# A change to a kernel

A Trainium2 kernel in raw Bass. Each change is traced through the code before it is run; then its result is given, and at the end why.

## The inputs

From the reference program:

~~~python
kernel_name = 'mk_conv_attn_hybrid_d2_conv_nhwc256_r2_eed214'
~~~

The reference program's inputs, by name, type and shape:

~~~text
x: float32 [4, 48, 48, 128]
L0_conv_sin: float32 [48, 48, 16]
L0_conv_cos: float32 [48, 48, 16]
L0_conv_mask: float32 [8, 2304, 2304]
L0_conv_Wq: float32 [128, 128]
L0_conv_bq: float32 [128]
L0_conv_Wk: float32 [128, 128]
L0_conv_bk: float32 [128]
L0_conv_Wv: float32 [128, 128]
L0_conv_bv: float32 [128]
L0_conv_dw_w: float32 [5, 5, 1, 128]
L0_conv_dw_b: float32 [128]
L0_conv_Wo: float32 [128, 128]
L0_conv_bo: float32 [128]
L1_attn_Wq: float32 [128, 128]
L1_attn_bq: float32 [128]
L1_attn_Wk: float32 [128, 128]
L1_attn_bk: float32 [128]
L1_attn_Wv: float32 [128, 128]
L1_attn_bv: float32 [128]
L1_ffn_Wr: float32 [128, 8]
L1_ffn_br: float32 [8]
L1_ffn_W1: float32 [8, 128, 256]
L1_ffn_b1: float32 [8, 256]
L1_ffn_W2: float32 [8, 256, 128]
L1_ffn_b2: float32 [8, 128]
L1_ffn_gamma: float32 [128]
L1_ffn_beta: float32 [128]
~~~

## The kernel

This version passes the check below. Parts that the changes do not touch are left out, as marked.

~~~python
from contextlib import ExitStack
import numpy as np
import concourse.bass as bass
from concourse import mybir
F32 = mybir.dt.float32
BF16 = mybir.dt.bfloat16
ALU = mybir.AluOpType
ACT = mybir.ActivationFunctionType
AX = mybir.AxisListType
P = 128
B, H, W, C = 4, 48, 48, 128
N = H * W
HEADS = 8
D = C // HEADS
TILES = N // P
HT = TILES // 2
GB = 3
GW = GB * P
NG = TILES // GB
CH = 2 * GW
NCH = N // CH
BANK = 512
GROUP = 4
PAD = 2
WP = W + 2 * PAD
# ... lines 26 to 28 left out
PIECES = TILES // 2
PIECE = -(-HALF_OUT // PIECES)
# ... lines 31 to 37 left out
FH = FF // P
# ... lines 39 to 41 left out
def sem_maker(nc, ctx, prefix):
    return lambda name: ctx.enter_context(nc.semaphore(f"{prefix}_{name}"))
def buffers(nc, ctx, prefix):
    def sb(name, shape, dt=F32):
        return ctx.enter_context(nc.sbuf_tensor(f"{prefix}_{name}", shape, dt))
    def ps(name, shape):
        return ctx.enter_context(nc.psum_tensor(f"{prefix}_{name}", shape, F32))
    return sb, ps
def alone(engine):
    engine.nop(nofuse=True)
def cols(b, g):
    return slice(g * b, (g + 1) * b)
def layer0_front(nc, a, s, ident, taps, conv_bias):
    with ExitStack() as ctx:
        sb, ps = buffers(nc, ctx, "f")
        sem = sem_maker(nc, ctx, "f")
        X = sb("X", [P, TILES, C])
# ... lines 59 to 68 left out
        V = sb("V", [P, HEADS, TILES, D])
        vpad = sb("vpad", [P, IMAGE_IN])
        weights = sb("weights", [P, 5, C])
        rows = sb("rows", [1, 6, C])
        biases = sb("biases", [P, 6])
        bv_all = sb("bv_all", [P, GB, C])
        ones = sb("ones", [1, P])
        eps = sb("eps", [P, 1])
        average = sb("average", [P, P])
        taps_row = sb("taps_row", [TAPS, C])
        stats = sb("stats", [P, NG, 6])
        mv = sb("mv", [P, 2])
# ... lines 81 to 83 left out
        sd = sb("sd", [P, 1])
        rstd = sb("rstd", [P, 1])
# ... lines 86 to 90 left out
        x_in = sem("x_in")
        constants = sem("constants")
        prep = sem("prep")
# ... lines 94 to 97 left out
        small_taken = sem("small_taken")
# ... lines 99 to 103 left out
        var_ready = sem("var_ready")
        sd_ready = sem("sd_ready")
# ... lines 106 to 136 left out
                sp.dma_start(X[:, cols(HT, half), :], s["x_tiles"][0][:, cols(HT, half), :]).then_inc(x_in, 16)
# ... lines 138 to 151 left out
                    sp.dma_start(X[:, cols(HT, half), :], s["x_tiles"][b + 1][:, cols(HT, half), :]).then_inc(x_in, 16)
# ... lines 153 to 259 left out
        def _(dve):
# ... lines 261 to 290 left out
            with dve.Fori(0, B) as b:
# ... lines 292 to 317 left out
                for g in range(NG):
# ... lines 319 to 321 left out
                    bias = bv_all[:, :, :].rearrange("p t (h d) -> p t h d", h=HEADS)
# ... lines 323 to 335 left out
def layer0_core(nc, a, s, ident, taps, conv_bias):
    with ExitStack() as ctx:
        sb, ps = buffers(nc, ctx, "c")
        sem = sem_maker(nc, ctx, "c")
# ... lines 340 to 342 left out
        S = sb("S", [P, B, N])
        part_max = sb("part_max", [P, B, NCH])
        row_max = sb("row_max", [P, B])
        PT = sb("PT", [P, 2, TILES, P])
        V_next = sb("V_next", [P, B * TILES, D])
        V = sb("V", [P, B * TILES, 2 * D])
        O = sb("O", [P, 2, B, P])
        vpad = sb("vpad", [P, 2 * HALF_IN])
        conv = sb("conv", [P, 2 * PIECE * PIECES])
        Sps = ps("Sps", [P, 2, 2, BANK])
        Tps = ps("Tps", [P, 3, BANK])
        Ops = ps("Ops", [P, B, P])
        k_in, v_in, tile_in = sem("k_in"), sem("v_in"), sem("tile_in")
        v_ones, v_placed = sem("v_ones"), sem("v_placed")
        s_ready, s_taken = sem("s_ready"), sem("s_taken")
        max_ready, shifted = sem("max_ready"), sem("shifted")
        t_ready, exp_done, pt_used = sem("t_ready"), sem("exp_done"), sem("pt_used")
        o_taken, o_stored = sem("o_taken"), sem("o_stored")
# ... lines 361 to 366 left out
        S_SLOTS, T_SLOTS, PT_SLOTS, O_SLOTS = 2, 3, 2, 1
        block = ctx.enter_context(nc.Block())
        @block.sync
        def _(sp):
# ... lines 371 to 376 left out
            def load_half(h):
                sp.dma_start(vpad[:, bass.ds((h % 2) * HALF_IN, HALF_IN)],
                             s["vpad_load"][h // 2][:, bass.ds((h % 2) * HALF_OUT, HALF_IN)]).then_inc(vpad_in, 16)
# ... lines 380 to 390 left out
            def store_tile(it):
# ... lines 392 to 394 left out
                h, qt = it // TILES, it % TILES
# ... lines 396 to 398 left out
            def step(it):
                sp.wait_ge(tile_in, 32 * (it + 2))
                sp.wait_ge(s_taken, IC * (it + 1) + S_SLOTS)
                load_tile(it + 2)
                store_tile(it)
# ... lines 404 to 480 left out
        def _(dve):
            dve.sem_inc(s_taken, S_SLOTS)
            dve.sem_inc(conv_stored, 16)
            with dve.Fori(0, ITERS // 2) as ip:
                h, piece = ip // PIECES, ip % PIECES
                def conv_tap(tap):
# ... lines 487 to 493 left out
                    dst = conv[:, bass.ds((h % 2) * (PIECE * PIECES) + piece * PIECE, PIECE)]
                    if tap == 0:
                        dve.tensor_scalar(dst, window, taps[:, 0:1], conv_bias[:, :], ALU.mult, ALU.add).then_inc(conv_step, 1)
                    else:
                        dve.scalar_tensor_tensor(out=dst, in0=window, scalar=taps[:, tap:tap + 1], in1=dst,
                                                 op0=ALU.mult, op1=ALU.add).then_inc(conv_step, 1)
                for t in range(2):
                    it = ip * 2 + t
                    for b in range(B):
                        for c in range(NCH):
# ... lines 504 to 506 left out
                            if c == 0:
                                dve.wait_ge(t_ready, IG * it + NG * (b + 1))
                            dve.wait_ge(s_ready, 2 * IC * ip + n + 1)
                            alone(dve)
                            dve.tensor_tensor_reduce(
# ... lines 512 to 515 left out
                                accum_out=part_max[:, b, c:c + 1]).then_inc(s_taken, 1)
                            if c < NCH - 1:
                                conv_tap(n)
                        dve.wait_ge(s_taken, 2 * IC * ip + n + 1 + S_SLOTS)
                        dve.tensor_reduce(row_max[:, b:b + 1], part_max[:, b, :], AX.X, ALU.max).then_inc(max_ready, 1)
# ... lines 521 to 523 left out
        def _(pe):
            pe.sem_inc(t_ready, IG)
            pe.sem_inc(pt_used, PT_SLOTS)
            def scores(it, t, b, c):
                if b == 0 and c == 0:
                    pe.wait_ge(tile_in, 32 * (it + 1))
                    pe.wait_ge(k_in, 48 * (it // TILES + 1))
                n = IC * t + NCH * b + c
                pe.wait_ge(s_taken, IC * it + NCH * b + c + 1)
                for k in range(2):
                    start = ((it // TILES) % 2) * (B * N) + (b * N + c * CH + k * GW)
                    last = pe.matmul(Sps[:, n % S_SLOTS, k, 0:GW], Q[:, t, b, :], K[:, bass.ds(start, GW)],
                                     start=True, stop=True)
                last.then_inc(s_ready, 1)
            def transposes(it, b, g):
# ... lines 539 to 542 left out
                for k in range(GB):
                    last = pe.transpose(Tps[:, g % T_SLOTS, cols(P, k)], S[:, b, cols(P, g * GB + k)], ident[:, :])
                last.then_inc(t_ready, 1)
            def values(it, b, c):
                if b == 0 and c == 0:
                    pe.wait_ge(o_taken, it)
                    pe.wait_ge(v_placed, it // TILES + 1)
                pe.wait_ge(exp_done, IG * it + NG * b + 2 * (c + 1) + T_SLOTS)
                for kt in range(2 * GB * c, 2 * GB * (c + 1)):
                    j = kt % COLS
                    last = pe.matmul(Ops[32 * j:32 * (j + 1), b, :], V[:, b * TILES + kt, :], PT[:, b % 2, kt, :],
                                     start=kt < COLS, stop=kt >= TILES - COLS)
                if c == NCH - 1:
                    last.then_inc(pt_used, 1)
            def iteration(it, t, start=False, end=False):
                for b in range(B):
                    for c in range(NCH):
                        if b + 2 < B:
                            scores(it, t, b + 2, c)
                        elif not end:
                            scores(it + 1, 1 - t, b + 2 - B, c)
                        transposes(it, b, 2 * c)
                        transposes(it, b, 2 * c + 1)
                        if c:
                            values(it, b, c - 1)
                        elif b:
                            values(it, b - 1, NCH - 1)
                        elif not start:
                            values(it - 1, B - 1, NCH - 1)
            for b in range(2):
                for c in range(NCH):
                    scores(0, 0, b, c)
            iteration(0, 0, start=True)
            iteration(1, 1)
            with pe.Fori(1, ITERS // 2 - 1) as ip:
                iteration(ip * 2, 0)
                iteration(ip * 2 + 1, 1)
            iteration(ITERS - 2, 0)
            iteration(ITERS - 1, 1, end=True)
            values(ITERS - 1, B - 1, NCH - 1)
def layer1_attention(nc, a, s, ident, x1):
    with ExitStack() as ctx:
# ... lines 585 to 601 stand in the diff
        weights = sb("weights", [P, 4, C])
        rows = sb("rows", [1, 4, C])
        biases = sb("biases", [P, 2])
        bo_all = sb("bo_all", [P, GB, C])
        bv_all = sb("bv_all", [P, GB, C])
        ones = sb("ones", [1, P])
        eps = sb("eps", [P, 1])
        stats = sb("stats", [P, TILES, 6])
        mv = sb("mv", [P, TILES, 2])
        sd = sb("sd", [P, TILES])
        rstd = sb("rstd", [P, TILES])
        part_max = sb("part_max", [P, 2, NCH])
        neg_max = sb("neg_max", [P, 2])
        total = sb("total", [P, 2])
        inv_total = sb("inv_total", [P, 2])
        Sps = ps("Sps", [P, 2, 2, BANK])
# ... lines 618 to 691 stand in the diff
            pe.wait_ge(constants, 2)
            for i in range(2):
                pe.matmul(Tps[:, 0, i:i + 1], rows[0:1, 1 + i, :], ones[0:1, 0:1], start=True, stop=True)
# ... lines 695 to 771 stand in the diff
                for k in range(GB):
# ... lines 773 to 867 stand in the diff
        sem = sem_maker(nc, ctx, "e")
        ln = sb("ln", [P, B * TILES, C])
        lnT = sb("lnT", [P, B, N])
        W1 = sb("W1", [P, E, FF])
        W2 = sb("W2", [P, E, FH * C])
        b1_rows = sb("b1_rows", [E * FH, P])
        b1 = sb("b1", [P, E, FH])
        b2 = sb("b2", [P, E, C])
        Wr = sb("Wr", [P, E])
        br = sb("br", [1, E])
        vectors = sb("vectors", [1, 2, C])
        gamma = sb("gamma", [P, 1, C])
        beta = sb("beta", [P, 1, C])
        ones = sb("ones", [P, P])
        eps = sb("eps", [P, 1])
        stats = sb("stats", [P, TILES, 6])
        mv = sb("mv", [P, TILES, 2])
        sd = sb("sd", [P, TILES])
        rstd = sb("rstd", [P, TILES])
        sums = sb("sums", [P, B, NG])
        means = sb("means", [P, B])
        r = sb("r", [B, 16, E])
        rc = sb("rc", [B, 16])
        greater = sb("greater", [B, E, 2 * E])
        choice = sb("choice", [B, 2 * TOPK, E])
# ... lines 893 to 898 left out
        hid = sb("hid", [P, 2, TOPK * FH, GW])
# ... lines 900 to 907 left out
        weights_in, constants, small_ready, small_taken = sem("weights_in"), sem("constants"), sem("small_ready"), sem("small_taken")
        ln_step, var_ready, sd_ready, ln_ready = sem("ln_step"), sem("var_ready"), sem("sd_ready"), sem("ln_ready")
        t_ready, t_taken = sem("t_ready"), sem("t_taken")
# ... lines 911 to 921 left out
        def _(sp):
# ... lines 923 to 925 left out
            sp.dma_start(b2[:, :, :], a["b2"].unsqueeze(0).to_broadcast([P, E, C])).then_inc(weights_in, 16)
# ... lines 927 to 930 left out
            with sp.Fori(0, B) as b:
                for half in range(2):
                    sp.wait_ge(out_ready, 2 * b + half + 1)
                    alone(sp)
                    sp.dma_start(out[b][:, cols(HT, half), :], ln[:, bass.ds(b * TILES + half * HT, HT), :]).then_inc(out_stored, 16)
            sp.wait_ge(out_stored, 32 * B)
        @block.gpsimd
        def _(pool):
            pool.memset(ones[:, :], 1.0).then_inc(constants, 1)
            pool.memset(eps[:, :], 1e-5).then_inc(constants, 1)
            pool.memset(greater[:, :, :], 0.0).then_inc(constants, 1)
            pool.wait_ge(small_taken, 3)
            with pool.Fori(0, B // 2) as bp:
                for t in range(2):
# ... lines 945 to 957 left out
                    for half in range(2):
                        pool.wait_ge(y_normed, 2 * b + half + 1)
                        alone(pool)
                        pool.tensor_tensor(tokens(ln, half), tokens(ln, half), everywhere(gamma[:, :, :]), ALU.mult).then_inc(scaled, 1)
                        pool.wait_ge(res_ready, b + 1)
                        pool.wait_ge(scaled, 2 * b + half + 1)
                        alone(pool)
                        pool.tensor_tensor(tokens(ln, half), tokens(ln, half), tokens(x1, half), ALU.add).then_inc(out_ready, 1)
        @block.scalar
        def _(act):
            act.sem_inc(t_taken, 2)
            act.sem_inc(h_taken, 4)
            with act.Fori(0, B) as b:
                act.wait_ge(var_ready, b + 1)
                act.activation(sd[:, :], mv[:, :, 1:2].rearrange("p t a -> p (t a)"), ACT.Sqrt, bias=eps[:, :]).then_inc(sd_ready, 1)
                for g in range(NG):
                    act.wait_ge(t_ready, NG * b + g + 1)
                    alone(act)
                    act.activation(lnT[:, bass.ds(b, 1), cols(GW, g)].rearrange("p a n -> p (a n)"), Rps[:, g % 2, 0:GW], ACT.Copy,
                                   accum_out=sums[:, bass.ds(b, 1), g:g + 1].rearrange("p a n -> p (a n)")).then_inc(t_taken, 1)
            act.wait_ge(route_dve, 2)
            act.activation(r[:, 1, :], r[:, 0, :], ACT.Exp, bias=rc[:, 0:1], accum_out=rc[:, 1:2]).then_inc(route_act, 1)
            act.wait_ge(route_dve, 9)
            act.activation(r[:, 6, :], r[:, 5, :], ACT.Exp, bias=rc[:, 3:4], accum_out=rc[:, 4:5]).then_inc(route_act, 1)
            act.wait_ge(route_dve, 17)
            act.activation(rc[:, 9:10], rc[:, 8:9], ACT.Exp).then_inc(route_act, 1)
            def gelu(b, g):
# ... lines 985 to 987 left out
                for i in range(HK):
                    act.wait_ge(h_ready, HK * n + i + 1)
                    act.activation(hid[:, g % 2, i, :], Hps[:, i, 0:GW], ACT.Gelu,
                                   bias=b1s[:, b % 2, i // FH, i % FH:i % FH + 1]).then_inc(h_taken, 1)
# ... lines 992 to 1057 left out
        def _(dve):
# ... lines 1059 to 1085 left out
            def step(instruction):
                steps[0] += 1
                instruction.then_inc(route_dve, 1)
                dve.wait_ge(route_dve, steps[0])
# ... lines 1090 to 1214 left out
    num = scratch("numerators", B * 4 * C * N)
    den = scratch("denominators", B * 4 * HEADS * N)
    inv = scratch("inverses", B * HEADS * N).rearrange("(b h n) -> b h n", b=B, h=HEADS)
    vpad = scratch("v_padded", B * C * IMAGE_IN).rearrange("(b c n) -> b c n", b=B, c=C)
    conv = scratch("conv_out", B * C * N)
    s = {
        "x_tiles": a["x"].rearrange("b h w c -> b (h w) c").rearrange("b (t p) c -> b p t c", p=P),
# ... lines 1222 to 1241 left out
        ident = ctx.enter_context(nc.sbuf_tensor("ident", [P, P], F32))
# ... lines 1243 to 1246 left out
        x1 = ctx.enter_context(nc.sbuf_tensor("x1", [P, B * TILES, C], F32))
# ... lines 1248 to 1269 left out
~~~

## The check

Each version is built for the chip and then run in the instruction-level simulator with its race detector on. The run must end, and the outputs must be finite and agree with the reference within bounds. A version can fail by a data race, a semaphore race, a deadlock, NaN or inf, wrong values, a read of memory that it has not written, or a refusal by the build. The simulator fills memory that was never written with NaN and refuses most reads of bytes that still belong to an earlier tile.

## Change 1, to the kernel above

~~~diff
--- before.py
+++ after.py
@@ -585,17 +585,18 @@
         sb, ps = buffers(nc, ctx, "l")
         sem = sem_maker(nc, ctx, "l")
         SEG = N // D
-        num = sb("num", [P, 4, N])
+        HN = N // 2
+        num = sb("num", [P, 4, HN])
         den = sb("den", [P, 4, SEG])
         den_sum = sb("den_sum", [P, SEG])
-        inv = sb("inv", [P, N])
+        z = sb("z", [P, N])
         conv = sb("conv", [P, N])
         xin = sb("xin", [P, TILES, C])
         ln = sb("ln", [P, TILES, C])
         lnT = sb("lnT", [P, N])
-        qT = sb("qT", [P, N])
-        kT = sb("kT", [P, N])
-        v = sb("v", [P, TILES, C])
+        qT = sb("qT", [P, 2 * N])
+        kT = sb("kT", [P, 2 * N])
+        v = sb("v", [P, 2 * TILES, C])
         q_tile = sb("q_tile", [P, 2, P])
         S = sb("S", [P, 2, N])
         PT = sb("PT", [P, TILES, P])
@@ -618,74 +619,118 @@
         Tps = ps("Tps", [P, 2, BANK])
         Ops = ps("Ops", [P, 2, BANK])
         weights_in, constants, small_ready, small_taken = sem("weights_in"), sem("constants"), sem("small_ready"), sem("small_taken")
-        num_in, den_in, inv_stored, inv_in = sem("num_in"), sem("den_in"), sem("inv_stored"), sem("inv_in")
-        den_step, inv_ready, z_step, z_ready = sem("den_step"), sem("inv_ready"), sem("z_step"), sem("z_ready")
+        den_in, half_in, conv_in, x_in = sem("den_in"), sem("half_in"), sem("conv_in"), sem("x_in")
+        inv_stored, inv_in = sem("inv_stored"), sem("inv_in")
+        den_step, inv_ready, sum_step, half_taken, z_ready = sem("den_step"), sem("inv_ready"), sem("sum_step"), sem("half_taken"), sem("z_ready")
         x_biased = sem("x_biased")
-        x1_ready, ln_step, var_ready, sd_ready, ln_ready = sem("x1_ready"), sem("ln_step"), sem("var_ready"), sem("sd_ready"), sem("ln_ready")
+        ln_step, var_ready, sd_ready, ln_ready = sem("ln_step"), sem("var_ready"), sem("sd_ready"), sem("ln_ready")
         t_ready, t_taken, o_ready, o_taken = sem("t_ready"), sem("t_taken"), sem("o_ready"), sem("o_taken")
         q_staged, s_ready, s_taken = sem("q_staged"), sem("s_ready"), sem("s_taken")
-        max_ready, p_ready, p_used, inv_step = sem("max_ready"), sem("p_ready"), sem("p_used"), sem("inv_step")
+        max_ready, p_ready, inv_step = sem("max_ready"), sem("p_ready"), sem("inv_step")
         T_SLOTS = O_SLOTS = S_SLOTS = 2
-        T_PRE = 3 * NG
-        T_USES = T_PRE + NG * TILES
-        O_PRE = 2 * NG
-        O_USES = O_PRE + TILES
         S_USES = NCH * TILES
+        PROJECT, TRANSPOSE, TO_Q, TO_K, TO_V = 8, 11, 12, 13, 14
+        T_PREP, O_PREP = 3 * NG, 2 * NG
+        def t_at(b, qt, last=False, after=True):
+            prep = 0 if last else sum(qt >= x if after else qt > x for x in (TRANSPOSE, TO_Q, TO_K))
+            return T_PREP + (T_PREP + NG * TILES) * b + NG * (qt + prep)
+        def o_at(b, qt, last=False, after=True):
+            prep = 0 if last else sum(qt >= x if after else qt > x for x in (PROJECT, TO_V))
+            return O_PREP + (O_PREP + TILES) * b + qt + NG * prep
         block = ctx.enter_context(nc.Block())
         @block.sync
         def _(sp):
+            def load_half(i, half):
+                sp.dma_start(num[:, :, :], s["o_load"][i][:, :, half * HN:(half + 1) * HN]).then_inc(half_in, 16)
+            def load_x(i):
+                for half in range(2):
+                    sp.dma_start(xin[:, cols(HT, half), :], s["x_tiles"][i][:, cols(HT, half), :]).then_inc(x_in, 16)
+            def spread_inverses(i):
+                sp.wait_ge(inv_ready, i + 1)
+                alone(sp)
+                sp.dma_start(s["inv_store"][i], den_sum[:, :]).then_inc(inv_stored, 16)
+                sp.wait_ge(inv_stored, 16 * (i + 1))
+                alone(sp)
+                sp.dma_start(z[:, :], s["inv_load"][i].unsqueeze(1).to_broadcast([HEADS, D, N])).then_inc(inv_in, 16)
+            sp.dma_start(den[:, :, :], s["den_load"][0]).then_inc(den_in, 16)
+            load_half(0, 0)
+            sp.dma_start(conv[:, :], s["conv"][0]).then_inc(conv_in, 16)
             for i, w in enumerate(("Wo0", "Wq1", "Wk1", "Wv1")):
                 sp.dma_start(weights[:, i, :], a[w]).then_inc(weights_in, 16)
             for i, w in enumerate(("bo0", "bq1", "bk1", "bv1")):
                 sp.dma_start(rows[:, i, :], a[w].rearrange("(a n) -> a n", a=1)).then_inc(weights_in, 16)
-            with sp.Fori(0, B) as b:
-                sp.wait_ge(o_taken, O_USES * b + O_SLOTS)
-                sp.dma_start(den[:, :, :], s["den_load"][b]).then_inc(den_in, 16)
-                sp.dma_start(num[:, :, :], s["o_load"][b]).then_inc(num_in, 16)
-                sp.dma_start(conv[:, :], s["conv"][b]).then_inc(num_in, 16)
-                for half in range(2):
-                    sp.dma_start(xin[:, cols(HT, half), :], s["x_tiles"][b][:, cols(HT, half), :]).then_inc(num_in, 16)
-                sp.wait_ge(inv_ready, b + 1)
-                sp.dma_start(s["inv_store"][b], den_sum[:, :]).then_inc(inv_stored, 16)
-                sp.wait_ge(inv_stored, 16 * (b + 1))
-                sp.dma_start(inv[:, :], s["inv_load"][b].unsqueeze(1).to_broadcast([HEADS, D, N])).then_inc(inv_in, 16)
+            load_x(0)
+            spread_inverses(0)
+            sp.wait_ge(half_taken, 1)
+            load_half(0, 1)
+            with sp.Fori(1, B) as i:
+                sp.wait_ge(z_ready, i)
+                alone(sp)
+                sp.dma_start(den[:, :, :], s["den_load"][i]).then_inc(den_in, 16)
+                load_half(i, 0)
+                sp.dma_start(conv[:, :], s["conv"][i]).then_inc(conv_in, 16)
+                sp.wait_ge(var_ready, i)
+                alone(sp)
+                load_x(i)
+                spread_inverses(i)
+                sp.wait_ge(half_taken, 2 * i + 1)
+                alone(sp)
+                load_half(i, 1)
         @block.gpsimd
         def _(pool):
             pool.memset(ones[:, :], 1.0).then_inc(constants, 1)
             pool.memset(eps[:, :], 1e-5).then_inc(constants, 1)
             pool.wait_ge(small_taken, 3)
             with pool.Fori(0, B) as b:
-                pool.wait_ge(num_in, 64 * (b + 1))
+                pool.wait_ge(x_in, 32 * (b + 1))
                 for g in range(NG):
                     last = pool.tensor_tensor(xin[:, cols(GB, g), :], xin[:, cols(GB, g), :], bo_all[:, :, :], ALU.add)
                 last.then_inc(x_biased, 1)
         @block.scalar
         def _(act):
+            def deviations(i):
+                act.wait_ge(var_ready, i + 1)
+                act.activation(sd[:, :], mv[:, :, 1:2].rearrange("p t a -> p (t a)"), ACT.Sqrt, bias=eps[:, :]).then_inc(sd_ready, 1)
+            def take_transposes(n):
+                for g in range(NG):
+                    act.wait_ge(t_ready, n + g + 1)
+                    act.activation(lnT[:, cols(GW, g)], Tps[:, g % 2, 0:GW], ACT.Copy).then_inc(t_taken, 1)
+            def take_projection(n, i, m):
+                for g in range(NG):
+                    act.wait_ge(t_ready, n + g + 1)
+                    alone(act)
+                    act.activation((qT, kT)[m][:, bass.ds((i % 2) * N + g * GW, GW)], Tps[:, g % 2, 0:GW], ACT.Identity,
+                                   bias=biases[:, m:m + 1]).then_inc(t_taken, 1)
+            def tile(b, qt, t, last=False, prepare=()):
+                act.wait_ge(max_ready, TILES * b + qt + 1)
+                act.activation(S[:, t, :], S[:, t, :], ACT.Exp, bias=neg_max[:, t:t + 1],
+                               accum_out=total[:, t:t + 1]).then_inc(p_ready, 1)
+                for step in prepare:
+                    step()
+                for g in range(NG):
+                    if g == 0:
+                        act.wait_ge(o_ready, o_at(b, qt, last))
+                    act.wait_ge(t_ready, t_at(b, qt, last) + g + 1)
+                    act.activation(PT[:, cols(GB, g), :], Tps[:, g % 2, 0:GW].rearrange("p (t q) -> p t q", t=GB),
+                                   ACT.Copy).then_inc(t_taken, 1)
             act.sem_inc(t_taken, T_SLOTS)
             act.wait_ge(small_taken, 3)
-            with act.Fori(0, B) as b:
-                act.wait_ge(var_ready, b + 1)
-                act.activation(sd[:, :], mv[:, :, 1:2].rearrange("p t a -> p (t a)"), ACT.Sqrt, bias=eps[:, :]).then_inc(sd_ready, 1)
-                for g in range(NG):
-                    act.wait_ge(t_ready, T_USES * b + g + 1)
-                    act.activation(lnT[:, cols(GW, g)], Tps[:, g % 2, 0:GW], ACT.Copy).then_inc(t_taken, 1)
-                for m in range(2):
-                    for g in range(NG):
-                        act.wait_ge(t_ready, T_USES * b + NG * (m + 1) + g + 1)
-                        act.activation((qT, kT)[m][:, cols(GW, g)], Tps[:, g % 2, 0:GW], ACT.Identity,
-                                       bias=biases[:, m:m + 1]).then_inc(t_taken, 1)
-                with act.Fori(0, TILES // 2) as qp:
-                    for t in range(2):
-                        qt = 2 * qp + t
-                        act.wait_ge(max_ready, TILES * b + qt + 1)
-                        act.activation(S[:, t, :], S[:, t, :], ACT.Exp, bias=neg_max[:, t:t + 1],
-                                       accum_out=total[:, t:t + 1]).then_inc(p_ready, 1)
-                        for g in range(NG):
-                            if g == 0:
-                                act.wait_ge(o_ready, O_USES * b + O_PRE + qt)
-                            act.wait_ge(t_ready, T_USES * b + T_PRE + NG * qt + g + 1)
-                            act.activation(PT[:, cols(GB, g), :], Tps[:, g % 2, 0:GW].rearrange("p (t q) -> p t q", t=GB),
-                                           ACT.Copy).then_inc(t_taken, 1)
+            deviations(0)
+            take_transposes(0)
+            take_projection(NG, 0, 0)
+            take_projection(2 * NG, 0, 1)
+            with act.Fori(0, B - 1) as b:
+                prepare = {
+                    TRANSPOSE - 1: [lambda: deviations(b + 1)],
+                    TRANSPOSE: [lambda: take_transposes(t_at(b, TRANSPOSE, after=False))],
+                    TO_Q: [lambda: take_projection(t_at(b, TO_Q, after=False), b + 1, 0)],
+                    TO_K: [lambda: take_projection(t_at(b, TO_K, after=False), b + 1, 1)],
+                }
+                for qt in range(TILES):
+                    tile(b, qt, qt % 2, prepare=prepare.get(qt, ()))
+            with act.Fori(0, TILES // 2) as qp:
+                for t in range(2):
+                    tile(B - 1, 2 * qp + t, t, last=True)
         @block.tensor
         def _(pe):
             pe.wait_ge(weights_in, 16 * 8)
@@ -695,77 +740,189 @@
             pe.matmul(Tps[:, 1, 0:C], ones[0:1, :], rows[0:1, 0, :], start=True, stop=True)
             pe.matmul(Tps[:, 1, C:2 * C], ones[0:1, :], rows[0:1, 3, :], start=True, stop=True).then_inc(small_ready, 1)
             pe.wait_ge(small_taken, 3)
-            with pe.Fori(0, B) as b:
-                def tps(n):
-                    pe.wait_ge(t_taken, T_USES * b + n + 1)
-                    return Tps[:, n % 2, 0:GW]
-                def ops(n):
-                    pe.wait_ge(o_taken, O_USES * b + n + 1)
-                    return Ops[:, n % 2, 0:GW]
-                def scores(qt, t):
-                    pe.wait_ge(q_staged, TILES * b + qt + 1)
-                    for c in range(NCH):
-                        n = NCH * t + c
-                        pe.wait_ge(s_taken, S_USES * b + NCH * qt + c + 1)
-                        for k in range(2):
-                            last = pe.matmul(Sps[:, n % 2, k, 0:GW], q_tile[:, t, :],
-                                             kT[:, c * CH + k * GW:c * CH + (k + 1) * GW], start=True, stop=True)
-                        last.then_inc(s_ready, 1)
-                def probabilities(qt, t):
-                    pe.wait_ge(p_ready, TILES * b + qt + 1)
-                    for g in range(NG):
-                        pe.wait_ge(t_taken, T_USES * b + T_PRE + NG * qt + g + 1)
-                        for k in range(GB):
-                            last = pe.transpose(Tps[:, g % 2, cols(P, k)], S[:, t, cols(P, g * GB + k)], ident[:, :])
-                        last.then_inc(t_ready, 1)
-                def values(qt, t):
-                    pe.wait_ge(o_taken, O_USES * b + O_PRE + qt + 1)
-                    for kt in range(TILES):
-                        if kt % GB == 0:
-                            pe.wait_ge(t_taken, T_USES * b + T_PRE + NG * qt + kt // GB + 1 + T_SLOTS)
-                        last = pe.matmul(Ops[:, t, 0:C], PT[:, kt, :], v[:, kt, :], start=kt == 0, stop=kt == TILES - 1)
-                    last.then_inc(o_ready, 1)
-                def tile(qt, t, ahead=True):
-                    if ahead:
-                        scores(qt + 1, 1 - t)
-                    probabilities(qt, t)
-                    values(qt, t)
-                pe.wait_ge(z_ready, b + 1)
-                for g in range(NG):
-                    dst = ops(g)
+            def project(i, n):
+                pe.wait_ge(z_ready, i + 1)
+                for g in range(NG):
+                    pe.wait_ge(o_taken, n + g + 1)
                     for k in range(GB):
-                        last = pe.matmul(dst[:, cols(P, k)], num[:, 0, cols(P, g * GB + k)], weights[:, 0, :],
+                        last = pe.matmul(Ops[:, g % 2, cols(P, k)], z[:, cols(P, g * GB + k)], weights[:, 0, :],
                                          start=True, stop=True)
                     last.then_inc(o_ready, 1)
-                pe.wait_ge(ln_ready, b + 1)
-                for g in range(NG):
-                    dst = tps(g)
+            def transpose_ln(i, n):
+                pe.wait_ge(ln_ready, i + 1)
+                for g in range(NG):
+                    pe.wait_ge(t_taken, n + g + 1)
                     for k in range(GB):
-                        last = pe.transpose(dst[:, cols(P, k)], ln[:, g * GB + k, :], ident[:, :])
+                        last = pe.transpose(Tps[:, g % 2, cols(P, k)], ln[:, g * GB + k, :], ident[:, :])
                     last.then_inc(t_ready, 1)
-                pe.wait_ge(t_taken, T_USES * b + NG + T_SLOTS)
-                for m in range(2):
-                    for g in range(NG):
-                        pe.matmul(tps(NG * (m + 1) + g), weights[:, 1 + m, :], lnT[:, cols(GW, g)],
-                                  start=True, stop=True).then_inc(t_ready, 1)
-                for g in range(NG):
-                    dst = ops(NG + g)
+            def to_q_or_k(m, n, first=False):
+                if first:
+                    pe.wait_ge(t_taken, n + T_SLOTS)
+                for g in range(NG):
+                    pe.wait_ge(t_taken, n + g + 1)
+                    pe.matmul(Tps[:, g % 2, 0:GW], weights[:, 1 + m, :], lnT[:, cols(GW, g)],
+                              start=True, stop=True).then_inc(t_ready, 1)
+            def to_v(n):
+                for g in range(NG):
+                    pe.wait_ge(o_taken, n + g + 1)
                     for k in range(GB):
-                        last = pe.matmul(dst[:, cols(P, k)], lnT[:, cols(P, g * GB + k)], weights[:, 3, :],
+                        last = pe.matmul(Ops[:, g % 2, cols(P, k)], lnT[:, cols(P, g * GB + k)], weights[:, 3, :],
                                          start=True, stop=True)
                     last.then_inc(o_ready, 1)
-                pe.wait_ge(t_taken, T_USES * b + T_PRE + T_SLOTS)
-                pe.wait_ge(o_taken, O_USES * b + O_PRE + O_SLOTS)
-                scores(0, 0)
-                with pe.Fori(0, TILES // 2 - 1) as qp:
-                    tile(2 * qp, 0)
-                    tile(2 * qp + 1, 1)
-                tile(TILES - 2, 0)
-                tile(TILES - 1, 1, ahead=False)
+            def scores(b, qt, t):
+                pe.wait_ge(q_staged, TILES * b + qt + 1)
+                for c in range(NCH):
+                    n = NCH * t + c
+                    pe.wait_ge(s_taken, S_USES * b + NCH * qt + c + 1)
+                    for k in range(2):
+                        last = pe.matmul(Sps[:, n % 2, k, 0:GW], q_tile[:, t, :],
+                                         kT[:, bass.ds((b % 2) * N + (c * CH + k * GW), GW)], start=True, stop=True)
+                    last.then_inc(s_ready, 1)
+            def attend(b, qt, t, last=False):
+                n = t_at(b, qt, last)
+                def values(g):
+                    if g == 0:
+                        pe.wait_ge(o_taken, o_at(b, qt, last) + 1)
+                    pe.wait_ge(t_taken, n + g + 1 + T_SLOTS)
+                    for kt in range(g * GB, (g + 1) * GB):
+                        product = pe.matmul(Ops[:, t, 0:C], PT[:, kt, :], v[:, bass.ds((b % 2) * TILES + kt, 1), :].rearrange("p t c -> p (t c)"),
+                                            start=kt == 0, stop=kt == TILES - 1)
+                    if g == NG - 1:
+                        product.then_inc(o_ready, 1)
+                pe.wait_ge(p_ready, TILES * b + qt + 1)
+                for g in range(NG):
+                    pe.wait_ge(t_taken, n + g + 1)
+                    for k in range(GB):
+                        block_t = pe.transpose(Tps[:, g % 2, cols(P, k)], S[:, t, cols(P, g * GB + k)], ident[:, :])
+                    block_t.then_inc(t_ready, 1)
+                    if g:
+                        values(g - 1)
+                values(NG - 1)
+            def projected(t_after, o_after):
+                pe.wait_ge(t_taken, t_after + T_SLOTS)
+                pe.wait_ge(o_taken, o_after + O_SLOTS)
+            project(0, 0)
+            transpose_ln(0, 0)
+            to_q_or_k(0, NG, first=True)
+            to_q_or_k(1, 2 * NG)
+            to_v(NG)
+            projected(T_PREP, O_PREP)
+            scores(0, 0, 0)
+            with pe.Fori(0, B - 1) as b:
+                prepare = {
+                    PROJECT: lambda: project(b + 1, o_at(b, PROJECT, after=False)),
+                    TRANSPOSE: lambda: transpose_ln(b + 1, t_at(b, TRANSPOSE, after=False)),
+                    TO_Q: lambda: to_q_or_k(0, t_at(b, TO_Q, after=False), first=True),
+                    TO_K: lambda: to_q_or_k(1, t_at(b, TO_K, after=False)),
+                    TO_V: lambda: to_v(o_at(b, TO_V, after=False)),
+                }
+                for qt in range(TILES):
+                    if qt in prepare:
+                        prepare[qt]()
+                    if qt + 1 < TILES:
+                        scores(b, qt + 1, (qt + 1) % 2)
+                    else:
+                        projected(t_at(b, TO_K), o_at(b, TO_V))
+                        scores(b + 1, 0, 0)
+                    attend(b, qt, qt % 2)
+            with pe.Fori(0, TILES // 2 - 1) as qp:
+                for t in range(2):
+                    scores(B - 1, 2 * qp + t + 1, 1 - t)
+                    attend(B - 1, 2 * qp + t, t, last=True)
+            scores(B - 1, TILES - 1, 1)
+            attend(B - 1, TILES - 2, 0, last=True)
+            attend(B - 1, TILES - 1, 1, last=True)
         @block.vector
         def _(dve):
+            def image(i, lo, hi):
+                return x1[:, bass.ds(i * TILES + lo, hi - lo), :]
+            def row(i, t):
+                return x1[:, bass.ds(i * TILES + t, 1), :].rearrange("p t c -> p (t c)")
+            def invert(i):
+                dve.wait_ge(den_in, 16 * (i + 1))
+                for x in (0, 2):
+                    last = dve.tensor_tensor(den[:, x, :], den[:, x, :], den[:, x + 1, :], ALU.add)
+                last.then_inc(den_step, 1)
+                dve.wait_ge(den_step, 2 * i + 1)
+                dve.tensor_tensor(den_sum[:, :], den[:, 0, :], den[:, 2, :], ALU.add).then_inc(den_step, 1)
+                dve.wait_ge(den_step, 2 * i + 2)
+                dve.reciprocal(den_sum[:, :], den_sum[:, :]).then_inc(inv_ready, 1)
+            def sum_half(i, half):
+                dve.wait_ge(half_in, 16 * (2 * i + half + 1))
+                for x in (0, 2):
+                    last = dve.tensor_tensor(num[:, x, :], num[:, x, :], num[:, x + 1, :], ALU.add)
+                last.then_inc(sum_step, 1)
+                dve.wait_ge(sum_step, 4 * i + 2 * half + 1)
+                dve.tensor_tensor(num[:, 0, :], num[:, 0, :], num[:, 2, :], ALU.add).then_inc(sum_step, 1)
+            def finish_half(i, half):
+                part = slice(half * HN, (half + 1) * HN)
+                dve.wait_ge(sum_step, 4 * i + 2 * half + 2)
+                if half == 0:
+                    dve.wait_ge(inv_in, 16 * (i + 1))
+                dve.tensor_tensor(z[:, part], num[:, 0, :], z[:, part], ALU.mult).then_inc(half_taken, 1)
+                dve.wait_ge(half_taken, 2 * i + half + 1)
+                if half == 0:
+                    dve.wait_ge(conv_in, 16 * (i + 1))
+                last = dve.tensor_tensor(z[:, part], z[:, part], conv[:, part], ALU.add)
+                if half == 1:
+                    last.then_inc(z_ready, 1)
+            def take_projected(i, n):
+                dve.wait_ge(x_biased, i + 1)
+                for g in range(NG):
+                    dve.wait_ge(o_ready, n + g + 1)
+                    alone(dve)
+                    dve.tensor_tensor(image(i, g * GB, (g + 1) * GB), Ops[:, g % 2, 0:GW].rearrange("p (t c) -> p t c", t=GB),
+                                      xin[:, cols(GB, g), :], ALU.add).then_inc(o_taken, 1)
+            def statistics(i, n):
+                dve.wait_ge(o_taken, n + NG + O_SLOTS)
+                alone(dve)
+                for t in range(TILES):
+                    last = dve.bn_stats(stats[:, t, :], row(i, t))
+                last.then_inc(ln_step, 1)
+            def variances(i):
+                dve.wait_ge(ln_step, 2 * i + 1)
+                alone(dve)
+                for t in range(TILES):
+                    last = dve.bn_aggr(mv[:, t, :], stats[:, t, :])
+                last.then_inc(var_ready, 1)
+            def normalise(i):
+                dve.wait_ge(sd_ready, i + 1)
+                dve.reciprocal(rstd[:, :], sd[:, :]).then_inc(ln_step, 1)
+                dve.wait_ge(ln_step, 2 * i + 2)
+                alone(dve)
+                for t in range(TILES):
+                    last = dve.tensor_scalar(ln[:, t, :], row(i, t), mv[:, t, 0:1], rstd[:, t:t + 1], ALU.subtract, ALU.mult)
+                last.then_inc(ln_ready, 1)
+            def take_v(i, n):
+                for g in range(NG):
+                    dve.wait_ge(o_ready, n + g + 1)
+                    alone(dve)
+                    dve.tensor_tensor(v[:, bass.ds((i % 2) * TILES + g * GB, GB), :], Ops[:, g % 2, 0:GW].rearrange("p (t c) -> p t c", t=GB),
+                                      bv_all[:, :, :], ALU.add).then_inc(o_taken, 1)
+            def stage(b, qt, t):
+                dve.tensor_copy(q_tile[:, t, :], qT[:, bass.ds((b % 2) * N + qt * P, P)]).then_inc(q_staged, 1)
+            def take_scores(b, qt, t, free):
+                for c in range(NCH):
+                    n = NCH * t + c
+                    if c == 0 and free is not None:
+                        dve.wait_ge(t_ready, free)
+                    dve.wait_ge(s_ready, S_USES * b + NCH * qt + c + 1)
+                    dve.tensor_scalar(S[:, t, cols(CH, c)].rearrange("p (k n) -> p k n", k=2), Sps[:, n % 2, :, 0:GW],
+                                      1.0, None, ALU.mult, ALU.max, accum_out=part_max[:, t, c:c + 1]).then_inc(s_taken, 1)
+                dve.wait_ge(s_taken, S_USES * b + NCH * (qt + 1) + S_SLOTS)
+                dve.tensor_reduce(neg_max[:, t:t + 1], part_max[:, t, :], AX.X, ALU.max, negate=True).then_inc(max_ready, 1)
+            def take_values(b, qt, t, last):
+                dve.wait_ge(p_ready, TILES * b + qt + 1)
+                dve.reciprocal(inv_total[:, t:t + 1], total[:, t:t + 1]).then_inc(inv_step, 1)
+                dve.wait_ge(inv_step, TILES * b + qt + 1)
+                dve.wait_ge(o_ready, o_at(b, qt, last) + 1)
+                alone(dve)
+                dve.scalar_tensor_tensor(out=row(b, qt), in0=Ops[:, t, 0:C], scalar=inv_total[:, t:t + 1], in1=row(b, qt),
+                                         op0=ALU.mult, op1=ALU.add).then_inc(o_taken, 1)
             dve.sem_inc(o_taken, O_SLOTS)
             dve.sem_inc(s_taken, S_SLOTS)
+            invert(0)
+            sum_half(0, 0)
             dve.wait_ge(small_ready, 1)
             dve.tensor_copy(biases[:, :], Tps[:, 0, 0:2]).then_inc(small_taken, 1)
             for dst, src in ((bo_all, Tps[:, 1, 0:C]), (bv_all, Tps[:, 1, C:2 * C])):
@@ -773,95 +930,62 @@
                     last = dve.tensor_copy(dst[:, k, :], src)
                 last.then_inc(small_taken, 1)
             dve.wait_ge(small_taken, 3)
-            with dve.Fori(0, B) as b:
-                def image(lo, hi):
-                    return x1[:, bass.ds(b * TILES + lo, hi - lo), :]
-                dve.wait_ge(den_in, 16 * (b + 1))
-                for n, (x, y, z) in enumerate(((0, 1, 0), (2, 3, 2))):
-                    last = dve.tensor_tensor(den[:, x, :], den[:, x, :], den[:, y, :], ALU.add)
-                last.then_inc(den_step, 1)
-                dve.wait_ge(den_step, 2 * b + 1)
-                dve.tensor_tensor(den_sum[:, :], den[:, 0, :], den[:, 2, :], ALU.add).then_inc(den_step, 1)
-                dve.wait_ge(den_step, 2 * b + 2)
-                dve.reciprocal(den_sum[:, :], den_sum[:, :]).then_inc(inv_ready, 1)
-                dve.wait_ge(num_in, 64 * (b + 1))
-                for x in (0, 2):
-                    last = dve.tensor_tensor(num[:, x, :], num[:, x, :], num[:, x + 1, :], ALU.add)
-                last.then_inc(z_step, 1)
-                dve.wait_ge(z_step, 3 * b + 1)
-                dve.tensor_tensor(num[:, 0, :], num[:, 0, :], num[:, 2, :], ALU.add).then_inc(z_step, 1)
-                dve.wait_ge(z_step, 3 * b + 2)
-                dve.wait_ge(inv_in, 16 * (b + 1))
-                dve.tensor_tensor(num[:, 0, :], num[:, 0, :], inv[:, :], ALU.mult).then_inc(z_step, 1)
-                dve.wait_ge(z_step, 3 * b + 3)
-                dve.tensor_tensor(num[:, 0, :], num[:, 0, :], conv[:, :], ALU.add).then_inc(z_ready, 1)
-                dve.wait_ge(x_biased, b + 1)
-                for g in range(NG):
-                    dve.wait_ge(o_ready, O_USES * b + g + 1)
-                    alone(dve)
-                    last = dve.tensor_tensor(image(g * GB, (g + 1) * GB), Ops[:, g % 2, 0:GW].rearrange("p (t c) -> p t c", t=GB),
-                                             xin[:, cols(GB, g), :], ALU.add).then_inc(o_taken, 1)
-                dve.wait_ge(o_taken, O_USES * b + NG + O_SLOTS)
-                alone(dve)
-                for t in range(TILES):
-                    last = dve.bn_stats(stats[:, t, :], image(t, t + 1).rearrange("p t c -> p (t c)"))
-                last.then_inc(ln_step, 1)
-                dve.wait_ge(ln_step, 2 * b + 1)
-                alone(dve)
-                for t in range(TILES):
-                    last = dve.bn_aggr(mv[:, t, :], stats[:, t, :])
-                last.then_inc(var_ready, 1)
-                dve.wait_ge(sd_ready, b + 1)
-                dve.reciprocal(rstd[:, :], sd[:, :]).then_inc(ln_step, 1)
-                dve.wait_ge(ln_step, 2 * b + 2)
-                for t in range(TILES):
-                    last = dve.tensor_scalar(ln[:, t, :], image(t, t + 1).rearrange("p t c -> p (t c)"), mv[:, t, 0:1], rstd[:, t:t + 1],
-                                             ALU.subtract, ALU.mult)
-                last.then_inc(ln_ready, 1)
-                for g in range(NG):
-                    dve.wait_ge(o_ready, O_USES * b + NG + g + 1)
-                    dve.tensor_tensor(v[:, cols(GB, g), :], Ops[:, g % 2, 0:GW].rearrange("p (t c) -> p t c", t=GB),
-                                      bv_all[:, :, :], ALU.add).then_inc(o_taken, 1)
-                def stage(qt, t):
-                    dve.wait_ge(small_taken, 3)
-                    dve.tensor_copy(q_tile[:, t, :], qT[:, bass.ds(qt * P, P)]).then_inc(q_staged, 1)
-                def take_scores(qt, t):
-                    for c in range(NCH):
-                        n = NCH * t + c
-                        if c == 0:
-                            dve.wait_ge(t_taken, T_USES * b + T_PRE + NG * (qt - 1) + T_SLOTS)
-                        dve.wait_ge(s_ready, S_USES * b + NCH * qt + c + 1)
-                        dve.tensor_scalar(S[:, t, cols(CH, c)].rearrange("p (k n) -> p k n", k=2), Sps[:, n % 2, :, 0:GW],
-                                          1.0, None, ALU.mult, ALU.max, accum_out=part_max[:, t, c:c + 1]).then_inc(s_taken, 1)
-                    dve.wait_ge(s_taken, S_USES * b + NCH * (qt + 1) + S_SLOTS)
-                    dve.tensor_reduce(neg_max[:, t:t + 1], part_max[:, t, :], AX.X, ALU.max, negate=True).then_inc(max_ready, 1)
-                def take_values(qt, t):
-                    dve.wait_ge(p_ready, TILES * b + qt + 1)
-                    dve.reciprocal(inv_total[:, t:t + 1], total[:, t:t + 1]).then_inc(inv_step, 1)
-                    dve.wait_ge(inv_step, TILES * b + qt + 1)
-                    dve.wait_ge(o_ready, O_USES * b + O_PRE + qt + 1)
-                    alone(dve)
-                    row = x1[:, bass.ds(b * TILES + qt, 1), :].rearrange("p t c -> p (t c)")
-                    dve.scalar_tensor_tensor(out=row, in0=Ops[:, t, 0:C], scalar=inv_total[:, t:t + 1], in1=row,
-                                             op0=ALU.mult, op1=ALU.add).then_inc(o_taken, 1)
-                def tile(qt, t, ahead=True, stage_ahead=True):
-                    if ahead:
-                        take_scores(qt + 1, 1 - t)
-                    if stage_ahead:
-                        stage(qt + 3, 1 - t)
-                    take_values(qt, t)
-                dve.wait_ge(t_taken, T_USES * b + T_PRE + T_SLOTS)
-                stage(0, 0)
-                stage(1, 1)
-                take_scores(0, 0)
-                stage(2, 0)
-                with dve.Fori(0, TILES // 2 - 2) as qp:
-                    tile(2 * qp, 0)
-                    tile(2 * qp + 1, 1)
-                tile(TILES - 4, 0)
-                tile(TILES - 3, 1, stage_ahead=False)
-                tile(TILES - 2, 0, stage_ahead=False)
-                tile(TILES - 1, 1, ahead=False, stage_ahead=False)
+            finish_half(0, 0)
+            sum_half(0, 1)
+            finish_half(0, 1)
+            take_projected(0, 0)
+            statistics(0, 0)
+            variances(0)
+            normalise(0)
+            take_v(0, NG)
+            dve.wait_ge(t_taken, T_PREP + T_SLOTS)
+            stage(0, 0, 0)
+            stage(0, 1, 1)
+            take_scores(0, 0, 0, None)
+            with dve.Fori(0, B - 1) as b:
+                before = {
+                    PROJECT: lambda: take_projected(b + 1, o_at(b, PROJECT, after=False)),
+                    TO_V: lambda: take_v(b + 1, o_at(b, TO_V, after=False)),
+                }
+                behind = {
+                    0: lambda: invert(b + 1),
+                    1: lambda: sum_half(b + 1, 0),
+                    3: lambda: finish_half(b + 1, 0),
+                    5: lambda: sum_half(b + 1, 1),
+                    6: lambda: finish_half(b + 1, 1),
+                    8: lambda: statistics(b + 1, o_at(b, PROJECT, after=False)),
+                    9: lambda: variances(b + 1),
+                    10: lambda: normalise(b + 1),
+                }
+                for qt in range(TILES):
+                    t = qt % 2
+                    if qt in before:
+                        before[qt]()
+                    if qt + 1 < TILES:
+                        take_scores(b, qt + 1, 1 - t, t_at(b, qt))
+                    else:
+                        take_scores(b + 1, 0, 0, t_at(b, qt))
+                    if qt + 2 < TILES:
+                        stage(b, qt + 2, t)
+                    else:
+                        if qt + 2 == TILES:
+                            dve.wait_ge(t_taken, t_at(b, TO_K, after=False) + T_SLOTS)
+                            alone(dve)
+                        stage(b + 1, qt + 2 - TILES, t)
+                    if qt in behind:
+                        behind[qt]()
+                    take_values(b, qt, t, last=False)
+            def last_tile(qt, t, ahead=1):
+                if ahead:
+                    take_scores(B - 1, qt + 1, 1 - t, t_at(B - 1, qt, True))
+                if ahead > 1:
+                    stage(B - 1, qt + 2, t)
+                take_values(B - 1, qt, t, last=True)
+            with dve.Fori(0, TILES // 2 - 1) as qp:
+                last_tile(2 * qp, 0, ahead=2)
+                last_tile(2 * qp + 1, 1, ahead=2)
+            last_tile(TILES - 2, 0)
+            last_tile(TILES - 1, 1, ahead=0)
 def layer1_ffn(nc, a, s, ident, x1, out):
     with ExitStack() as ctx:
         sb, ps = buffers(nc, ctx, "e")
~~~

### Trace

1. Hunks, in order.
   - Buffers: `num` becomes [P,4,HN], `inv` becomes `z`, and `qT`, `kT`, `v` double to two image halves.
   - Semaphores and index functions: `half_in`, `conv_in`, `x_in`, `sum_step`, `half_taken`; `t_at` and `o_at` number the uses of `Tps` and `Ops`.
   - SP: prologue loads for image 0, then a loop i=1..3. Pool: waits on `x_in`.
   - ACT and PE: image b+1 is prepared inside image b's 18 tiles; the last image runs in its own loop.
   - DVE: the same split, through `before` and `behind`.

2. Space and constants. N=2304, TILES=18, NG=6, GW=384, HN=1152. Bytes per partition: five buffers of 18432 (`num`, `qT`, `kT`, `v`, `S`) give 92160; six of 9216 (`z`, `conv`, `xin`, `ln`, `lnT`, `PT`) give 55296; small buffers are about 12.5 KB. With `x1` (36864) and `ident` (512) the sum is near 197 KB of about 212,800 bytes. Unseen lines hold `taps` and the like, but the net growth is only 9216 bytes. PSUM stays at 4+2+2 banks.

3. `Tps` numbering. Per image there are 18+108=126 uses. With base 18+126b, PE at qt=11 runs `transpose_ln` at `t_at(b,11,after=False)` = 66, then `attend` at 72. At qt=12 `to_q` is at 78 and `attend` at 84; at qt=13 `to_k` is at 90 and `attend` at 96. At qt=17 `attend` is at 120..125, and image b+1 starts at 126. ACT takes in that order, because `tile` runs `prepare` before its own six takes. All bases are even, so `g % 2` is the correct slot.

4. `Ops` numbering. 30 uses per image, base 12+30b: `project` at 8..13, `attend` 8 at 14, `to_v` at 20..25, `attend` 14 at 26, `attend` 17 at 29. Parity equals qt%2, matching `Ops[:, t, 0:C]`. PE's `pe.wait_ge(o_taken, n + g + 1)` against an initial 2 means that use n+g-2 has been taken. DVE calls `take_projected` at 8 and `take_v` at 14 before those tiles' values, so its order agrees.

5. Could SP overwrite something live? `load_half(i, 0)`, the `den` load and the `conv` load follow `sp.wait_ge(z_ready, i)`, posted by the final add of image i-1. `num` was last read by the multiply before it. Half 1 follows `half_taken` 2i+1, when the multiply has consumed `num[:, 0]`; rows 1..3 were read earlier, and that multiply waits on `sum_step`. For i=0 the prologue uses `half_taken` 1. These all hold.

6. `z` is loaded with inverses while PE might still be projecting? `spread_inverses(i)` waits `inv_ready` i+1, from `invert(i)` at qt=0 of iteration i-1. DVE took the whole projection of i-1 at qt=8 of iteration i-2 (the prologue for i=1), after `o_ready`. PE has therefore finished reading `z`. `den_sum` is rewritten only after DVE passed `inv_in` for the earlier image, which follows `inv_stored`.

7. `xin`: `load_x(i)` waits `var_ready` i, which follows `take_projected(i-1)`, whose reads waited for `x_biased`. Pool waits 32(b+1), the full count of two DMAs, and no later load can be in flight then. The Trainium skill says only the full 16 per DMA means landed; `half_in`, `den_in`, `conv_in` and `inv_in` each have one unfinished DMA at a time.

8. `sum_step` for image i: half 0 gives 4i+1, 4i+2; half 1 gives 4i+3, 4i+4, as waited. `half_taken` is 2i+half+1. `z_ready` comes once per image, on half 1. The half 0 add has no increment of its own, but it precedes the half 1 multiply and add on VectorE's strict FIFO. A next op there starts after the pipe empties unless overlap is allowed, and several waits separate the two.

9. Layer norm chain. `statistics(b+1)` waits `o_taken` 20+30b+6+2, exactly the state after the six takes. `variances` at qt=9 gives `var_ready`; ACT's `deviations` runs in tile 10 after its exp; `normalise` at DVE qt=10 waits `sd_ready`; PE's `transpose_ln` at qt=11 waits `ln_ready`. Is there a circle? ACT's exp 10 needs max 10, made at DVE qt=9 before `variances`, so ACT can reach `deviations`. PE's `attend(10)` needs ACT's takes, which come after. No cycle arises.

10. `lnT` and `ln` reuse. ACT writes `lnT` for b+1 after transposes that PE issues far after the last `to_v`, and MATMULs complete in program order. `to_q_or_k(..., first=True)` waits n+T_SLOTS: every transpose taken. DVE rewrites `ln` after waiting on later `t_ready` counts.

11. Tile loop around qt=11: `take_scores(b,12,0,t_at(b,11))` waits for uses through the six transposes, issued before `scores(b,12)`; ACT takes them after exp 11, whose max was posted at DVE qt=10. At qt=12, `to_q` is taken after exp 12, whose max comes from DVE qt=11. It advances.

12. S slot: `free` = start of attend qt, so the transposes of qt-1 (the slot's previous user) are complete. At the image boundary `t_at(b,17)` covers tile 16, and `t_at(b+1,0)` = 18+126(b+1) covers tile 17. The last image uses `last=True` with no preparation terms. `total` is overwritten only after max qt+2, posted after `take_values(qt)`.

13. Staging. `stage(b, qt+2, t)` follows `take_scores(qt+1)`; the slot's earlier reader, scores qt, finished before `take_scores(qt)` ended. At qt=16 DVE waits `t_at(b,13,after=False)`+2 = 92+18+126b, covering `to_q` uses 78..83. So `qT` of b+1 is written. The last loop stages up to tile 17, 18 per image.

14. Halves of `kT` and `v`. PE at qt=17 calls `projected(t_at(b,TO_K), o_at(b,TO_V))`: local 96+2 and 26+2, after all of K and V. Image b+1's writes hit the half of b-1, whose scores and values DVE has already consumed.

15. `values(g-1)` interleaves with transposes: Tps and Ops are different banks, so the clear by `start=kt == 0` cannot touch another open group. PT group g-1 is waited by n+g+2. PT's overwrite is guarded at g==0 by `o_ready` at `o_at`, which includes attend qt-1.

16. Legality: dynamic moving operands on PE after a wait already occur in `layer0_core` (`K[:, bass.ds(start, GW)]`). Register-offset SP, ACT and DVE accesses that follow waits here mostly carry `alone`; `stage` inside the loop has no wait in front, except at qt=16 where `alone` follows. Integers i=0 and B-1 suit `bass.ds`. Lambdas are called within their own trip. GpSimd touches only SBUF.

17. First DMAs lost `sp.wait_ge(o_taken, ...O_SLOTS)`; at b=0 that was met by this block's own `dve.sem_inc`, so it ordered nothing about the preceding layer's stores.

18. Forecast: no fault found. The riskiest new access is the `z` load over a buffer PE reads, closed by `sp.wait_ge(inv_ready, i + 1)` behind `take_projected`. The residual risk is an unseen builder limit on the unrolled expressions. The version is expected to pass.

Verdict before the run: it passes the check (chance of passing: 86 in 100).

### Result

The version passed the check.

## Why change 1 passed

A near version failed with a data race:

~~~text
PsumBankConflict: PSUM bank conflict (core 0): DVE READ(l_Ops) and the earlier PE WRITE(l_Ops) both use PSUM bank 6, partitions 0-31, and nothing orders them: the earlier instruction is PE instruction #24877 and engine DVE is only synchronized with PE instructions through #24874.
Prior Instruction I-6133 :  PE Matmult out=[dt.float32@l_Ops_set+256:[[1024, 128], [1, 128]]] in=[dt.float32@l_weights_set:[[512, 128], [1, 128]], dt.float32@l_z_set+256:[[2304, 128], [1, 128]]] start_tensor_calc=True stop_tensor_calc=True tile_size=(128, 128) tile_position=(0, 0)  update:S[l_o_ready]++1
[cut]
~~~

From that version to this one:

~~~diff
--- before.py
+++ after.py
@@ -630,5 +630,5 @@
         T_SLOTS = O_SLOTS = S_SLOTS = 2
         S_USES = NCH * TILES
-        PROJECT, TRANSPOSE, TO_Q, TO_K, TO_V = 7, 11, 12, 13, 14
+        PROJECT, TRANSPOSE, TO_Q, TO_K, TO_V = 8, 11, 12, 13, 14
         T_PREP, O_PREP = 3 * NG, 2 * NG
         def t_at(b, qt, last=False, after=True):
@@ -722,5 +722,5 @@
             with act.Fori(0, B - 1) as b:
                 prepare = {
-                    TRANSPOSE - 2: [lambda: deviations(b + 1)],
+                    TRANSPOSE - 1: [lambda: deviations(b + 1)],
                     TRANSPOSE: [lambda: take_transposes(t_at(b, TRANSPOSE, after=False))],
                     TO_Q: [lambda: take_projection(t_at(b, TO_Q, after=False), b + 1, 0)],
@@ -954,6 +954,6 @@
                     5: lambda: sum_half(b + 1, 1),
                     6: lambda: finish_half(b + 1, 1),
-                    7: lambda: statistics(b + 1, o_at(b, PROJECT, after=False)),
-                    8: lambda: variances(b + 1),
+                    8: lambda: statistics(b + 1, o_at(b, PROJECT, after=False)),
+                    9: lambda: variances(b + 1),
                     10: lambda: normalise(b + 1),
                 }
~~~

`project` writes `Ops[:, g % 2, ...]`, but its wait `pe.wait_ge(o_taken, n + g + 1)` only frees use n+g-2, because `dve.sem_inc(o_taken, O_SLOTS)` gives 2 in advance. Slot and wait agree only when n is even. This rule comes from the code. With `PROJECT` = 8, `o_at(b, PROJECT, after=False)` is 20+30b. Group 0 waits for use 18+30b, which is tile 6 in the same slot 0, and group 1 waits for tile 7. Then `attend` 8, at 26+30b, waits for group 4.

With `PROJECT` = 7, n is 19+30b. Group 0 writes slot 0 but waits only through use 17+30b (tile 5). Tile 6, use 18+30b in slot 0, may still be unread: `finish_half(b + 1, 1)` posts `z_ready` before `take_values` of tile 6, so PE can start.

The message fits. The matmul reads `l_z_set+256`, writes `l_Ops_set+256` and increments `l_o_ready`, so it closes group 0, and the bank is 6. The DVE read is likely `take_values` of tile 6; its instruction is cut. DVE is synchronized through #24874, likely the last product of tile 6, three before #24877. The Trainium skill gives a chip-side harm: a same-bank, same-quadrant collision raises an error and readers mostly get wrong data (not run).

The trace in hindsight. The forecast was right. Step 4 came nearest to the deciding point: its bases 8 and 20 over 12+30b are even, and its "use n+g-2 has been taken" is correct. It compared only `attend`'s parity with `t`, and did not say that `project`'s `g % 2` needs an even n. Step 18 named the `z` load instead; step 6 closes that load soundly, but the near version broke at the `Ops` slots. The run settles for the checker step 18's doubt about a builder limit; step 16's account of what the build accepts was partly a guess about builder behaviour. It also settles what step 17 left open, whether the first DMAs are ordered after the preceding layer's stores, which rests on left-out lines.

To carry over. When a batch of work is inserted into a two-slot PSUM rotation whose slot index is local (`g % 2`) but whose wait uses a global use number, check that the batch starts at an even use number. Check also that the previous user of each slot is the one the wait covers, both entering and leaving the batch.
